# A change to a kernel

A Trainium2 kernel in raw Bass. Each change is traced through the code before it is run; then its result is given, and at the end why.

## The inputs

From the reference program:

~~~python
kernel_name = 'mk_adj_resnorm_d4_adj_256_d163e9'
~~~

The reference program's inputs, by name, type and shape:

~~~text
x: float32 [128, 64, 256]
adj: float32 [64, 64]
L0_gnn_W1: float32 [256, 128]
L0_gnn_b1: float32 [128]
L0_gnn_W2: float32 [128, 256]
L0_gnn_b2: float32 [256]
L1_gnn_Wg0: float32 [256, 256]
L1_gnn_bg0: float32 [256]
L1_gnn_Wg1: float32 [256, 256]
L1_gnn_bg1: float32 [256]
L1_gnn_Wih: float32 [4, 1024, 256]
L1_gnn_Whh: float32 [4, 1024, 256]
L1_gnn_bih: float32 [4, 1024]
L1_gnn_bhh: float32 [4, 1024]
L2_gnn_W1: float32 [512, 256]
L2_gnn_b1: float32 [512]
L2_gnn_g1: float32 [512]
L2_gnn_be1: float32 [512]
L2_gnn_W2: float32 [256, 512]
L2_gnn_b2: float32 [256]
L2_gnn_g2: float32 [256]
L2_gnn_be2: float32 [256]
L3_gnn_Wq: float32 [256, 128]
L3_gnn_bq: float32 [128]
L3_gnn_Wk: float32 [256, 128]
L3_gnn_bk: float32 [128]
L3_gnn_Wv: float32 [256, 128]
L3_gnn_bv: float32 [128]
L3_gnn_Wo: float32 [128, 256]
L3_gnn_bo: float32 [256]
L3_gnn_alpha: float32 []
L3_gnn_gamma: float32 []
~~~

## The kernel

This version passes the check below. Parts that the changes do not touch are left out, as marked.

~~~python
from collections import namedtuple
from contextlib import ExitStack
import concourse.bass as bass
import numpy as np
from concourse import mybir
F32, F32R = mybir.dt.float32, mybir.dt.float32r
ALU = mybir.AluOpType
ACT = mybir.ActivationFunctionType
AX_X = mybir.AxisListType.X
NODES = 64
LEAF = 16
LEAVES = NODES // LEAF
FIRST_SWEEPS = 2 * LEAF
MORE_SWEEPS = (LEAF, 27 * LEAF)
FIRST_NEWTON = 9
MORE_NEWTON = 20
EPS = 2.0 ** -24
TINY = 1e-33
BATCH, WIDTH = 128, 256
TOKENS = BATCH * NODES
TILE = 128
TILES = 4
GROUP = TILE * TILES
GROUPS = TOKENS // GROUP
KD = WIDTH // 128
HID0 = 128
HID2 = 512
FC2 = HID2 // 128
HEAD = 128
SKIPS = 4
NORM_EPS = 1e-5
MASKED = -1e9
def tables():
    r = np.arange(128)
    m, n = np.meshgrid(np.arange(NODES), np.arange(NODES), indexing="ij")
    k16 = np.arange(LEAF)
    cuts = [[LEAF - 1, 3 * LEAF - 1], [2 * LEAF - 1]]
    def merge_rows(level, off):
        width = 2 * LEAF << level
        return np.array([[row == cuts[level][lane // width] + off for lane in range(NODES)] for row in range(NODES)])
    every = {
        "ident": r[:, None] == r[None, :],
        "ident2": r[:, None] % NODES == np.arange(NODES)[None, :],
        "ones": np.ones((128, 128)),
        "step": np.tile(np.arange(128) > 63, (128, 1)),
        "spike": np.tile(np.arange(128) == 63, (128, 1)),
# ... lines 47 to 52 stand in the diff
        "cut": np.isin(np.arange(NODES), [LEAF - 1, 2 * LEAF - 1, 3 * LEAF - 1])[:, None],
        "cutnext": np.isin(np.arange(NODES), [LEAF, 2 * LEAF, 3 * LEAF])[:, None],
        "half": m // (2 * LEAF) == n // (2 * LEAF),
        "fold": np.arange(NODES)[:, None] % (2 * LEAF) == np.arange(2 * LEAF)[None, :],
        "pair": np.arange(NODES)[:, None] // LEAF % 2 == np.arange(2 * LEAF)[None, :] // LEAF,
        "last0": merge_rows(0, 0), "first0": merge_rows(0, 1),
        "last1": merge_rows(1, 0), "first1": merge_rows(1, 1),
    }
    at, parts, where = 0, [], {}
    for name, a in every.items():
        full = np.zeros((128, a.shape[1]), np.float32)
        full[:a.shape[0]] = a
        where[name] = (at, a.shape[0], a.shape[1])
        at += a.shape[1]
        parts.append(full)
    return np.concatenate(parts, 1), where
class Stage(ExitStack):
    def __init__(self, nc):
        super().__init__()
        self.nc, self.semaphores = nc, []
    def semaphore(self, name):
        self.semaphores.append(self.enter_context(self.nc.semaphore(name)))
        return self.semaphores[-1]
    def __exit__(self, *raised):
        if self.semaphores and not raised[0]:
            numbers = sorted(sem.num for sem in self.semaphores)
            starts = [n for n in numbers if n - 1 not in numbers]
            ends = [n + 1 for n in numbers if n + 1 not in numbers]
            with self.nc.Block() as block:
                @block.gpsimd
                def _(pool):
                    for start, end in zip(starts, ends):
                        pool.sem_clear(range(start, end))
        return super().__exit__(*raised)
def magnitude(dve, out, x):
    return dve.scalar_tensor_tensor(out, x, -1.0, x, ALU.mult, ALU.max)
class Count:
    def __init__(self):
        self.n = 0
    def one(self):
        self.n += 1
        return 1
def tridiagonalise(nc, ctx, t, sym, qT, ps, diag, sub, sup, load):
    N, STEPS, SPAN = NODES, NODES - 2, 8
    def sb(name, shape):
        return ctx.enter_context(nc.sbuf_tensor("td_" + name, shape, F32))
    def sem(name):
        return ctx.semaphore("td_" + name)
    rows = [sb(f"row{i}", [N, N]) for i in range(2)]
    mixed, own_n, minus_S = (sb(name, [N, N]) for name in ("mixed", "own_n", "minus_S"))
    turned = [sb(f"turned{i}", [N, N]) for i in range(2)]
    junk = [sb(f"junk{i}", [N, N]) for i in range(4)]
    names = ("norm2", "r_col", "half_sign", "signed2", "norm", "inv", "signed", "prod", "m", "inv_m", "inv_head", "tail2",
             "no_tail", "b", "beta", "b_beta", "uy", "factor", "u_col", "b_u", "b_p", "pu", "b_pu", "x")
    wide = {name: sb("c_" + name, [N, STEPS]) for name in names}
    ident, ones = t["ident"][0:N, 0:N], t["ones"][0:N, 0:1]
# ... lines 109 to 124 stand in the diff
        @block.vector
        def _(dve):
            tt, ts, stt, ttr = dve.tensor_tensor, dve.tensor_scalar, dve.scalar_tensor_tensor, dve.tensor_tensor_reduce
            done = Count()
            chain = [chains[-1]]
            count = {}
            def mark(*made):
                count[made] = done.n + 1
                return done.one()
            def after(*made):
                dve.wait_ge(chain[0], max(count[m] for m in made))
            def minus_update(i):
                e = i + 1
                dve.wait_ge(b_u_ready, i + 1)
                stt(minus_S[:, e:], p[i % 2][:, e:], col("b_u", i), sym[:, e:], ALU.mult,
                    ALU.subtract).then_inc(chain[0], mark("minus_S", i))
# ... lines 141 to 164 stand in the diff
                stt(col("x", i), col("b_u", i), col("b_pu", i), col("b_p", i), ALU.mult,
                    ALU.subtract).then_inc(chain[0], mark("x", i))
            def signed(i):
                dve.wait_ge(norm_ready, i + 1)
                dve.reciprocal(col("inv", i), col("norm", i)).then_inc(chain[0], mark("inv", i))
                if i == 0:
                    after(("half_sign", i))
                tt(col("signed2", i), col("norm2", i), col("half_sign", i),
                   ALU.mult).then_inc(chain[0], mark("signed2", i))
                tt(col("signed", i), col("norm", i), col("half_sign", i), ALU.mult).then_inc(chain[0], mark("signed", i))
                after(("signed2", i))
                tt(col("prod", i), col("signed2", i), col("inv", i), ALU.mult).then_inc(chain[0], mark("prod", i))
            def update(i):
                after(("x", i), ("minus_S", i))
                stt(sym[:, i + 1:], rows[i % 2][:, i + 1:], col("x", i), minus_S[:, i + 1:], ALU.mult,
                    ALU.subtract).then_inc(s_ready, 1)
            def m(i):
                after(("prod", i))
                tt(col("m", i), col("prod", i), col("signed", i), ALU.add).then_inc(m_ready, 1)
            def scalars(i):
                r, e = rows[i % 2], i + 1
                head = r[:, e:e + 1]
                dve.wait_ge(m_ready, i + 1)
                tt(head, col("m", i), head, ALU.add).then_inc(chain[0], mark("head", i))
                dve.wait_ge(no_tail_ready, i + 1)
                dve.reciprocal(col("inv_m", i), col("m", i)).then_inc(chain[0], mark("inv_m", i))
                after(("head", i))
                dve.reciprocal(col("inv_head", i), head).then_inc(chain[0], mark("inv_head", i))
                after(("inv_m", i))
                stt(col("b", i), col("tail2", i), 0.0, col("inv_m", i), ALU.is_gt,
                    ALU.mult).then_inc(chain[0], mark("b", i))
                dve.wait_ge(y_ready, i + 1)
                ttr(junk[2][:, e:], y[i % 2][:, e:], r[:, e:], 1.0, 0.0, ALU.mult, ALU.add,
                    col("uy", i)).then_inc(chain[0], mark("uy", i))
                after(("b", i), ("inv_head", i))
                tt(col("beta", i), col("b", i), col("inv_head", i), ALU.mult).then_inc(beta_ready, 1)
            def mix(i):
                e = i + 1
                dve.wait_ge(beta_ready, i + 1)
                tt(col("b_beta", i), col("b", i), col("beta", i), ALU.mult).then_inc(chain[0], mark("b_beta", i))
                if e < STEPS:
                    dve.wait_ge(own_n_ready, i + 1)
                    stt(mixed[:, e + 1:], y[i % 2][:, e + 1:], col("b", i), own_n[:, e + 1:], ALU.mult,
                        ALU.subtract).then_inc(chain[0], mark("mixed", i))
# ... lines 209 to 215 stand in the diff
                if i:
                    row(i)
                    b_pu(i - 1)
                    minus_update(i - 1)
# ... lines 220 to 226 stand in the diff
                m(i)
                scalars(i)
                mix(i)
                if i % SPAN == 0:
                    dve.wait_ge(chain[0], done.n)
                    chain[0], done.n = chains[i // SPAN], 0
                    count = dict.fromkeys(count, 0)
                pu(i)
            last = STEPS - 1
            after(("factor", last))
            b_pu(last)
            minus_update(last)
            x(last)
            update(last)
            dve.wait_ge(s_ready, STEPS + 1)
            ttr(junk[0][:, :], sym[:, :], ident, 1.0, 0.0, ALU.mult, ALU.add, diag).then_inc(chain[0], done.one())
            ttr(junk[1][:, :], sym[:, :], t["sup"][:, :], 1.0, 0.0, ALU.mult, ALU.add, sup).then_inc(begun, 1)
            dve.wait_ge(first_ready, 2)
            dve.tensor_copy(sub, own[0][:, 0:1]).then_inc(chain[0], done.one())
            dve.wait_ge(chain[0], done.n)
        @block.scalar
        def _(act):
            act.activation(warm[:, :], ones, ACT.Sqrt).then_inc(warm_ready, 1)
            act.wait_ge(warm_ready, 1)
            def turn(i):
                act.wait_ge(tq_ready, i + 1)
                act.wait_ge(b_u_ready, i + 1)
                if i >= 2:
                    act.wait_ge(q_ready, i - 1)
                act.activation(turned[i % 2][:, :], tq[i % 2], ACT.Copy, scale=col("b_u", i)).then_inc(turned_ready, 1)
            for i in range(STEPS):
# ... lines 258 to 267 stand in the diff
                act.wait_ge(m_ready, i + 1)
                act.activation(col("u_col", i), ident[:, e:e + 1], ACT.Identity, bias=col("r_col", i),
                               scale=col("m", i)).then_inc(u_ready, 1)
                if e < STEPS:
                    act.wait_ge(no_tail_ready, i + 1)
                    act.wait_ge(own_ready, i + 1)
                    act.activation(own_n[:, e + 1:], own[i % 2][:, e + 1:], ACT.Copy,
                                   scale=col("no_tail", i)).then_inc(own_n_ready, 1)
                act.wait_ge(u_ready, i + 1)
                act.wait_ge(beta_ready, i + 1)
# ... lines 278 to 284 stand in the diff
            def turn(i):
                if i:
                    pe.wait_ge(q_ready, i)
                else:
                    pe.wait_ge(begun, 1)
                pe.matmul(tq[i % 2], col("u_col", i).to_broadcast([N, N]), qT[:, :], start=True,
# ... lines 291 to 296 stand in the diff
                          stop=True).then_inc(y_ready, 1)
                if i + 1 < STEPS:
                    pe.matmul(own[i % 2], ident[:, e:e + 1].to_broadcast([N, N]), sym[:, :], start=True,
                              stop=True).then_inc(own_ready, 1)
                pe.wait_ge(u_ready, i + 1)
                pe.matmul(p[i % 2], col("u_col", i).to_broadcast([N, N]), sym[:, :], start=True,
                          stop=True).then_inc(p_ready, 1)
                pe.matmul(p_col[i % 2], sym[:, :], col("u_col", i), start=True, stop=True).then_inc(p_col_ready, 1)
                turn(i)
            pe.wait_ge(begun, 2)
            pe.matmul(own[0][:, 0:1], t["sup"][:, :], sup, start=True, stop=True).then_inc(first_ready, 1)
        @block.sync
        def _(sp):
            load(sp)
        @block.gpsimd
        def _(pool):
            for i in range(STEPS):
                pool.wait_ge(turned_ready, i + 1)
                pool.tensor_tensor(qT[:, :], qT[:, :], turned[i % 2][:, :], ALU.subtract).then_inc(q_ready, 1)
            pool.wait_ge(q_ready, STEPS)
def split_leaves(nc, ctx, t, ps, diag, sub, sup, leaf):
    def sb(name, shape):
        return ctx.enter_context(nc.sbuf_tensor("lf_" + name, shape, F32))
    N = NODES
    chain, cols_ready, rows_ready = (ctx.semaphore("lf_" + s)
                                     for s in ("chain", "cols_ready", "rows_ready"))
    col = sb("col", [N, 12])
    absub, abssup, most, unscale, tmp, d_cut = (col[:, i:i + 1] for i in range(6))
    absrows = sb("absrows", [N, 3, N])
    rows = ps[0:N, 0, 0:3 * N].rearrange("p (a n) -> p a n", a=3)
    cutrows = ps[0:N, 1, 0:2 * N].rearrange("p (a n) -> p a n", a=2)
    masked = sb("masked", [N, 2, N])
    natural = sb("natural", [N, 2, LEAF])
    ends = sb("ends", [N, 4])
    blend = sb("blend", [N, 3, LEAF])
    with nc.Block() as block:
        @block.vector
        def _(dve):
            done = Count()
            magnitude(dve, absub, sub).then_inc(chain, done.one())
            magnitude(dve, abssup, sup).then_inc(chain, done.one())
            dve.wait_ge(chain, done.n)
            magnitude(dve, tmp, diag).then_inc(chain, done.one())
            dve.wait_ge(chain, done.n)
            dve.tensor_tensor(d_cut, tmp, abssup, ALU.max).then_inc(chain, done.one())
            dve.wait_ge(chain, done.n)
            dve.tensor_copy(leaf["start"], d_cut).then_inc(cols_ready, 1)
            dve.wait_ge(rows_ready, 1)
            dve.tensor_reduce(most, rows[:, 0, :], AX_X, ALU.max).then_inc(chain, done.one())
            dve.wait_ge(chain, done.n)
            dve.tensor_copy(leaf["norm"], most).then_inc(chain, done.one())
            dve.reciprocal(unscale, most).then_inc(chain, done.one())
            dve.wait_ge(chain, done.n)
            for c in (diag, sub, sup, absub, abssup):
                dve.tensor_scalar(c, c, unscale, None, ALU.mult).then_inc(chain, done.one())
            dve.wait_ge(chain, done.n)
            dve.tensor_scalar(tmp, abssup, t["cut"][:, :], diag, ALU.mult, ALU.subtract).then_inc(chain, done.one())
            dve.wait_ge(chain, done.n)
            dve.tensor_scalar(d_cut, absub, t["cutnext"][:, :], tmp, ALU.mult, ALU.add).then_inc(chain, done.one())
# ... lines 356 to 374 left out
            dve.tensor_scalar(leaf["turn"], leaf["qr"], 2.0, -1.0, ALU.mult, ALU.add).then_inc(chain, done.one())
# ... lines 376 to 402 left out
        def _(pe):
            ident = t["ident"][0:N, 0:N]
            pe.wait_ge(cols_ready, 1)
            pe.matmul(rows[:, 0, :], leaf["start"].to_broadcast([N, N]), ident, start=True,
                      stop=True).then_inc(rows_ready, 1)
            pe.wait_ge(cols_ready, 2)
            pe.matmul(cutrows[:, 0, :], leaf["start"].to_broadcast([N, N]), ident, start=True, stop=True)
            pe.matmul(cutrows[:, 1, :], sup.to_broadcast([N, N]), ident, start=True, stop=True).then_inc(rows_ready, 1)
def sweep_leaves(nc, ctx, t, ps, leaf, x, big, w1, landed):
    N, L, n1, SPAN, BASE = NODES, LEAF, LEAF - 1, 4, 2
    def sb(name, *shape):
        return ctx.enter_context(nc.sbuf_tensor("sw_" + name, [N, *shape], F32))
    def sem(name):
        return ctx.semaphore("sw_" + name)
    d, z = leaf["d"], leaf["z"]
    names = ("ee", "es", "H2", "s4", "R", "dd", "thr", "ns", "pre", "hs", "hsR", "nv", "node", "eb", "dm1", "dm", "dnn", "ad1",
             "dxx", "ndx", "pp", "N2", "rY", "ppn", "ppx", "GX", "G", "x1", "tst", "nm", "eem", "eY", "up", "down",
             "q", "xx", "junk", "zp", "q1", "zero", "flip")
# ... lines 421 to 434 left out
    one = sb("one", 2)
# ... lines 436 to 442 left out
    begun, loop_chain, *after_round = (sem(s) for s in ("begun", "loop", *(f"round{i}" for i in range(len(MORE_SWEEPS)))))
# ... lines 444 to 455 left out
    with nc.Block() as block:
        @block.vector
        def _(dve):
            tt, ts, stt, scan = dve.tensor_tensor, dve.tensor_scalar, dve.scalar_tensor_tensor, dve.tensor_tensor_scan
            done = Count()
            chain = [begun]
            count = {}
            def mark(made):
                count[made] = done.n + 1
                return done.one()
# ... lines 466 to 470 left out
            def after(*made):
                reach(chain[0], max(count[m] for m in made))
# ... lines 473 to 478 left out
            def begin():
# ... lines 480 to 491 left out
                ts(E["junk"], leaf["e"][:, 0:n1], leaf["unit"], None, ALU.mult).then_inc(c, done.one())
                ts(E["xx"], leaf["e"][:, 0:n1], 0.0, 2.0, ALU.is_ge, ALU.mult).then_inc(c, done.one())
                dve.wait_ge(c, done.n)
                tt(E["ee"], E["junk"], E["junk"], ALU.mult).then_inc(c, mark("ee"))
                ts(E["es"], E["xx"], -1.0, None, ALU.add).then_inc(c, mark("es"))
                stt(E["dd"], d[:, 0:n1], EPS * EPS, d[:, 1:L], ALU.mult, ALU.mult).then_inc(c, done.one())
                tt(SH[1][:, 2, :], d[:, 0:n1], d[:, 1:L], ALU.subtract).then_inc(c, mark("H"))
# ... lines 499 to 501 left out
            def sweep(turn, before, following, last=None):
# ... lines 503 to 515 left out
                ts(E["hs"], SH[turn % 2][:, 2, :], 0.0, 0.5, ALU.is_ge, ALU.subtract).then_inc(chain[0], mark("hs"))
# ... lines 517 to 539 left out
                dve.tensor_tensor_reduce(E["junk"], st[:, 1:L], E["nv"], 1.0, 0.0, ALU.mult, ALU.add,
# ... lines 541 to 572 left out
                stt(V["ndx"], st[:, 0:L], nsig, V["dxx"], ALU.mult, ALU.subtract).then_inc(chain[0], mark("ndx"))
# ... lines 574 to 595 left out
                ts(sg[:, :], Pp[:, :], 0.0, 0.5, ALU.is_ge, ALU.subtract).then_inc(sg_ready, 1)
# ... lines 597 to 626 left out
                tt(d, V["G"], V["x1"], ALU.subtract).then_inc(chain[0], mark("d"))
# ... lines 628 to 637 left out
                tt(SH[following % 2][:, 2, :], d[:, 0:n1], d[:, 1:L], ALU.subtract).then_inc(chain[0], mark("H"))
# ... lines 639 to 660 left out
            def flips():
                next_chain(after_round[-1])
                dve.wait_ge(pool_done, 1)
                ts(E["junk"], SA[:, 2, :], leaf["turn"], 0.0, ALU.mult, ALU.is_ge).then_inc(chain[0], mark("right"))
# ... lines 665 to 667 left out
                stt(E["nv"], SA[:, 1, :], 0.0, E["junk"], ALU.is_ge, ALU.is_equal).then_inc(chain[0], mark("same"))
# ... lines 669 to 679 left out
            dve.wait_ge(begun, done.n)
# ... lines 681 to 705 left out
        def _(act):
# ... lines 707 to 709 left out
            def sweep(turn, before):
# ... lines 711 to 715 left out
                act.activation(V["dm"], V["dm1"], ACT.Identity, bias=1.0, scale=1.0).then_inc(dm_ready, 1)
                act.wait_ge(neb_ready, turn)
                act.activation(E["eb"], C1[:, 1, 1, BASE + 2:BASE + 1 + L], ACT.Copy, scale=-1.0).then_inc(eb_ready, 1)
# ... lines 719 to 722 left out
            def move_turned(g):
# ... lines 724 to 726 left out
                act.activation(xT[:, :, :], XT, ACT.Copy).then_inc(xt_moved, 1)
            def move_product(g):
                act.wait_ge(xw_ready, g + 1)
                act.activation(big[:, 0, g * GROUP:(g + 1) * GROUP], XW, ACT.Copy).then_inc(xw_moved, 1)
# ... lines 731 to 748 left out
        def _(pool):
# ... lines 750 to 755 left out
            def sweep(turn, before):
# ... lines 757 to 790 left out
                if before:
                    reach(q1_ready, before)
                    tt(z, V["q1"], CZ[:, 1, 1:L + 1], ALU.subtract).then_inc(z_ready, 1)
# ... lines 794 to 796 left out
            def turn_z(turn):
# ... lines 798 to 808 left out
                tt(z, V["q1"], CZ[:, 1, 1:L + 1], ALU.subtract).then_inc(z_ready, 1)
# ... lines 810 to 836 left out
        def _(pe):
            landed(pe)
            for g in range(GROUPS):
                if g:
                    pe.wait_ge(xt_moved, g)
                for k in range(KD):
                    for i in range(TILES):
                        mm = pe.transpose(XT[:, k, i * TILE:(i + 1) * TILE],
                                          x[:, g * TILES + i, k * 128:(k + 1) * 128], t["ident"][:, :])
# ... lines 846 to 857 left out
class Merge:
    def __init__(self, nc, ctx, t, ps, leaf, level):
# ... lines 860 to 862 left out
        self.own = t["fold"] if level == 0 else t["ident"][0:NODES, 0:NODES]
        wide = [NODES, self.width]
        (self.d, self.rel0, self.dd, self.right, self.z, self.zz2, self.inact, self.act, self.nearest, self.zz,
         self.guarded, self.rel, self.t1, self.p, self.zp, self.junk, self.za, self.zs, self.vec) = (
# ... lines 867 to 871 left out
        one = sb("one", [NODES, len(names) + FIRST_NEWTON])
# ... lines 873 to 877 left out
        (self.chain, self.loop, self.d_ready, self.z_ready, self.nact_ready, self.moving_ready, self.total_ready,
         self.vec_ready, self.n2_ready, self.vt_ready, self.vt_moved, self.root_ready, self.prod_ready) = (
            ctx.semaphore(f"mg{level}_" + s) for s in (
# ... lines 881 to 885 left out
        self.done = Count()
def join_leaves(nc, ctx, t, ps, leaf, lam, qT, m, splits, landed):
    N = NODES
# ... lines 889 to 893 left out
    def sem(name):
        return ctx.semaphore("jl_" + name)
# ... lines 896 to 902 left out
    junk = sb("junk", [N, N])
# ... lines 904 to 913 left out
    with nc.Block() as block:
        @block.vector
        def _(dve):
            tt, ts, stt, ttr = (dve.tensor_tensor, dve.tensor_scalar, dve.scalar_tensor_tensor,
# ... lines 918 to 924 left out
            def poles(g, lam):
# ... lines 926 to 929 left out
                ts(g.rel0[:, :], g.D, lam, None, ALU.subtract).then_inc(chain, done.one())
# ... lines 931 to 941 left out
            def interval(g, lam, rho, rho2):
# ... lines 943 to 950 left out
                ttr(g.junk[:, :], g.zz2[:, :], g.own[:, :], 1.0, 0.0, ALU.mult, ALU.add,
# ... lines 952 to 1002 left out
                ttr(g.zp[:, :], g.p[:, :], g.zz[:, :], 1.0, 0.0, ALU.mult, ALU.add, s["a"]).then_inc(chain, done.one())
                dve.wait_ge(chain, done.n)
                ttr(g.junk[:, :], g.zp[:, :], g.p[:, :], 1.0, 0.0, ALU.mult, ALU.add, s["b"]).then_inc(chain, done.one())
# ... lines 1006 to 1017 left out
                ts(g.rel[:, :], g.guarded[:, :], s["shift"], s["actc"], ALU.subtract, ALU.mult).then_inc(chain, done.one())
# ... lines 1019 to 1023 left out
                ts(g.keep[:, :], t["ident"][0:N, 0:N], s["nact"], None, ALU.mult).then_inc(g.nact_ready, 1)
                tt(s["org"], s["shift"], lam, ALU.add).then_inc(chain, done.one())
                dve.wait_ge(chain, done.n)
            def newton(g, u, u_next, chain, done):
# ... lines 1028 to 1032 left out
                ttr(g.zp[:, :], g.p[:, :], g.zz[:, :], 1.0, 0.0, ALU.mult, ALU.add, s["a"]).then_inc(chain, done.one())
                dve.wait_ge(chain, done.n)
                ttr(g.junk[:, :], g.zp[:, :], g.p[:, :], 1.0, 0.0, ALU.mult, ALU.add, s["b"]).then_inc(chain, done.one())
# ... lines 1036 to 1061 left out
            def vectors(g, u):
# ... lines 1063 to 1069 left out
                ttr(g.junk[:, :], g.vec[:, :], g.vec[:, :], 1.0, 0.0, ALU.mult, ALU.add,
# ... lines 1071 to 1092 left out
            ttr(junk[:, 0:LEAF], leaf["d"], t["unit"][:, :], 1.0, 0.0, ALU.mult, ALU.add,
# ... lines 1094 to 1113 left out
            ttr(junk[:, :], M0.PROD, coupleT[:, :], 1.0, 0.0, ALU.mult, ALU.add,
# ... lines 1115 to 1130 left out
            for rows in halves:
                dve.tensor_copy(m["spread"][rows, rows], U[rows, :]).then_inc(u_moved, 1)
# ... lines 1133 to 1135 left out
        def _(act):
            def root(g):
                act.wait_ge(g.vt_ready, 1)
                act.activation(g.vT[:, :], g.VT, ACT.Copy).then_inc(g.vt_moved, 1)
                act.wait_ge(g.n2_ready, 1)
                act.activation(g.s["nn"], g.s["n2b"], ACT.Sqrt).then_inc(g.root_ready, 1)
            for half in range(2):
                act.activation(twin[:, half, :], t["ident"][0:N, 0:N], ACT.Copy).then_inc(twin_ready, 1)
            act.wait_ge(zct_ready, 1)
            act.activation(zcT[:, :], ZCT, ACT.Copy).then_inc(zct_moved, 1)
            act.activation(minus[:, :], t["ident"][:, :], ACT.Copy, scale=-1.0).then_inc(minus_ready, 1)
            landed(act)
            for raw, high, _ in splits:
                act.activation(high.bitcast(F32R), raw, ACT.Copy).then_inc(high_ready, 1)
            for i, (_, _, low) in enumerate(splits):
                act.wait_ge(rest_ready, i + 1)
                act.activation(low.bitcast(F32R), REST, ACT.Copy).then_inc(rest_moved, 1)
            root(M0)
            act.wait_ge(wt_ready, 1)
            act.activation(wT[:, :], WT, ACT.Copy).then_inc(wt_moved, 1)
            root(M1)
            act.wait_ge(ut_ready, 1)
            for rows in halves:
                act.activation(m["spreadT"][rows, rows], UT[rows, :], ACT.Copy).then_inc(ut_moved, 1)
            act.wait_ge(ut_moved, 3)
        @block.tensor
        def _(pe):
            ident = t["ident"][0:N, 0:N]
# ... lines 1164 to 1166 left out
            def turn_vectors(g):
                pe.wait_ge(g.nact_ready, 1)
                pe.matmul(g.VT, g.own[:, :], g.keep[:, :], start=True, stop=False)
                pe.wait_ge(g.vec_ready, 1)
                pe.matmul(g.VT, g.vec[:, :], ident, start=False, stop=True).then_inc(g.vt_ready, 1)
# ... lines 1172 to 1179 left out
            pe.matmul(M0.D, lam_half[:, :], M0.own[:, :], start=True, stop=True).then_inc(M0.d_ready, 1)
            pe.transpose(ZCT, flat, ident).then_inc(zct_ready, 1)
            pe.wait_ge(couple_ready, 2)
            pe.transpose(CT, couple[:, 1, :], ident).then_inc(ct_ready, 1)
            pe.wait_ge(minus_ready, 1)
            for i, (raw, high, _) in enumerate(splits):
# ... lines 1186 to 1188 left out
                pe.matmul(REST, t["ident"][:, :], raw, start=True, stop=False)
# ... lines 1190 to 1196 left out
            pe.matmul(M1.D, lam1[:, :].to_broadcast([N, N]), ident, start=True, stop=True).then_inc(M1.d_ready, 1)
            pe.wait_ge(zrow_ready, 1)
            pe.matmul(M1.Z, zrow[:, :].to_broadcast([N, N]), ident, start=True, stop=True).then_inc(M1.z_ready, 1)
            pe.wait_ge(znt_ready, 1)
            pe.wait_ge(rest_moved, len(splits))
            pe.transpose(Z1, znT[:, :], ident).then_inc(z1_ready, 1)
# ... lines 1203 to 1210 left out
            pe.transpose(U, ut[:, :, :].rearrange("p a n -> p (a n)"), ident).then_inc(u_ready, 1)
# ... lines 1212 to 1215 left out
    N = NODES
# ... lines 1217 to 1229 left out
def block_diagonal(dve, chain, done, out, src):
    for half in range(2):
        rows = slice(NODES * half, NODES * (half + 1))
        dve.tensor_copy(out[rows, NODES * half:NODES * (half + 1)], src[rows, :]).then_inc(chain, done.one())
def prepare(nc, ctx, t, ps, m, adj, adjT, bg0, alpha, gamma, sym, landed):
    N = NODES
# ... lines 1236 to 1238 left out
    rows = sb("rows", [128, 4, N])
    names = ("outdeg", "indeg", "own", "deg", "live", "safe", "dinv", "deg2", "dinv2", "parent", "mix", "half")
    c = {name: cols[:, i:i + 1] for i, name in enumerate(names)}
    chain, deg_ready, dinv_ready, cols_ready, rows_ready, half_ready = (
        ctx.semaphore("pr_" + s) for s in (
# ... lines 1244 to 1246 left out
    with nc.Block() as block:
# ... lines 1248 to 1258 left out
        def _(pe):
            pe.wait_ge(cols_ready, 1)
            for i, name in enumerate(("dinv", "dinv2", "mix", "outdeg")):
                mm = pe.matmul(rowps[:, i, :], c[name][0:N, :].to_broadcast([N, 128]), t["ident"][0:N, 0:N],
# ... lines 1263 to 1265 left out
        def _(dve):
# ... lines 1267 to 1270 left out
            dve.tensor_tensor_reduce(work[:, :], adj[:, :], ident2[:, :], 1.0, 0.0, ALU.mult, ALU.add,
                                     c["own"]).then_inc(chain, done.one())
            dve.wait_ge(chain, done.n)
            ts(c["deg"], c["outdeg"], c["indeg"], c["own"], ALU.add, ALU.subtract).then_inc(chain, done.one())
# ... lines 1275 to 1285 left out
            dve.tensor_copy(rows[:, :, :], rowps).then_inc(chain, done.one())
            stt(lap[:, :], ident2[:, :], c["deg"], adj[:, :], ALU.mult, ALU.subtract).then_inc(chain, done.one())
            stt(lapT[:, :], ident2[:, :], c["deg"], adjT[:, :], ALU.mult, ALU.subtract).then_inc(chain, done.one())
# ... lines 1289 to 1292 left out
            stt(lap[:, :], lap[:, :], c["dinv"], rows[:, 0, :], ALU.mult, ALU.mult).then_inc(chain, done.one())
            stt(lapT[:, :], lapT[:, :], c["dinv"], rows[:, 0, :], ALU.mult, ALU.mult).then_inc(chain, done.one())
            stt(work[:, :], work[:, :], c["dinv2"], rows[:, 1, :], ALU.mult, ALU.mult).then_inc(chain, done.one())
# ... lines 1296 to 1301 left out
            tt(work[:, :], adjT[:, :], ident2[:, :], ALU.subtract).then_inc(chain, done.one())
            dve.wait_ge(chain, done.n)
            tt(work[:, :], work[:, :], rows[:, 2, :], ALU.mult).then_inc(chain, done.one())
# ... lines 1305 to 1314 left out
class CountedNorm:
    def __init__(self, nc, ctx, name, sums=None, memory=None, shared=None):
# ... lines 1317 to 1323 left out
        self.added, self.measured, self.var_ready, self.rstd_ready, self.half_ready, self.powered, self.written = (
            ctx.semaphore(name + s) for s in (
# ... lines 1326 to 1345 left out
        done = 2 * TILES * g
# ... lines 1347 to 1361 left out
    def normalise(self, act, g, out, tiles=range(TILES)):
        act.wait_ge(self.rstd_ready, g + 1)
        for i in tiles:
            act.activation(out[:, i, :], self.r(g)[:, i, :], ACT.Identity, bias=self.shift[:, i, :],
                           scale=self.rstd[:, i, :]).then_inc(self.written, 1)
# ... lines 1367 to 1375 left out
def spectral_and_mixing(nc, ctx, memory, ps, m, w, x, residual, big, first, biases, first_nodes):
    def sb(name, shape):
        return memory.enter_context(nc.sbuf_tensor("s_" + name, shape, F32))
    def sem(name):
        return ctx.semaphore("s_" + name)
# ... lines 1381 to 1396 left out
    STEPS = GROUPS + 4
# ... lines 1398 to 1403 left out
    def tensor(pe):
# ... lines 1405 to 1470 left out
        for s in range(STEPS - 1):
# ... lines 1472 to 1488 left out
    def scalar(act):
# ... lines 1490 to 1492 left out
        def move_mixed(g):
# ... lines 1494 to 1496 left out
            act.activation(mixed[:, :], MIXED, ACT.Copy).then_inc(uh_moved, 1)
        def move_a1(g):
# ... lines 1499 to 1501 left out
            act.activation(agg1[:, HIGH].bitcast(F32R), A1, ACT.Copy).then_inc(a1_moved, 1)
# ... lines 1503 to 1505 left out
        def move_b(g):
# ... lines 1507 to 1509 left out
            act.activation(agg2[:, HIGH].bitcast(F32R), B, ACT.Copy).then_inc(b_moved, 1)
# ... lines 1511 to 1513 left out
        for s in range(STEPS):
# ... lines 1515 to 1526 left out
    def vector(dve):
# ... lines 1528 to 1558 left out
        def low(g, moved, agg, psum, given):
            dve.wait_ge(moved, g + 1)
            dve.tensor_tensor(agg[:, LOW].bitcast(F32R), psum, agg[:, HIGH], ALU.subtract).then_inc(given, 1)
        for s in range(STEPS):
# ... lines 1563 to 1578 left out
    def gpsimd(pool):
# ... lines 1580 to 1584 left out
        def split_weights(g):
# ... lines 1586 to 1590 left out
            else:
                pool.wait_ge(split, half + 1)
                pool.tensor_tensor(low[:, at].bitcast(F32R), raw[:, at], high[:, at], ALU.subtract).then_inc(split, 1)
# ... lines 1594 to 1596 left out
        for g in range(GROUPS):
# ... lines 1598 to 1607 left out
            if g == 14:
                first_nodes.subtract(pool)
# ... lines 1610 to 1652 left out
class BatchNorm:
    def __init__(self, nc, ctx, semaphores, name, stats, chunks, bias, gain, shift, scale, offset):
# ... lines 1655 to 1657 left out
        self.scale, self.offset, self.per = scale, offset, chunks // 2
# ... lines 1659 to 1661 left out
        self.aggregated, self.chain, self.var_ready, self.power_ready = (
            [semaphores.semaphore(f"{name}{s}{i}") for i in range(2)] for s in (
# ... lines 1664 to 1677 left out
    def finish(self, eng, i, own_power=False):
# ... lines 1679 to 1684 left out
        eng.tensor_tensor(diff, self.bias[:, at], mean, ALU.subtract).then_inc(self.chain[i], 1)
# ... lines 1686 to 1688 left out
        eng.tensor_tensor(self.scale[:, at], var[:, :, 0], self.gain[:, at], ALU.mult).then_inc(self.chain[i], 1)
        eng.wait_ge(self.chain[i], 3)
        eng.tensor_tensor(diff, diff, self.scale[:, at], ALU.mult).then_inc(self.chain[i], 1)
# ... lines 1692 to 1695 left out
class FirstNodes:
    def __init__(self, big, nodes_in, chain, ready):
        self.cut, self.nodes_in, self.chain, self.ready = Windows(big, 1), nodes_in, chain, ready
# ... lines 1699 to 1703 left out
    def subtract(self, pool):
        pool.wait_ge(self.chain, KD)
        for k in range(KD):
            pool.tensor_tensor(self.part(k, 1).bitcast(F32R), self.cut.nodes(k, 0, 0), self.part(k, 0),
                               ALU.subtract).then_inc(self.chain, 1)
        pool.wait_ge(self.chain, 2 * KD)
        pool.sem_inc(self.ready, 1)
def lstm_and_widen(nc, ctx, memory, t, ps, m, big, x, sources, biases, kept, odd, nodes_in, even, w, wide,
# ... lines 1712 to 1716 left out
    I, FG, G, O = range(4)
# ... lines 1718 to 1726 left out
    raw_landed, raw_ready, raw_used, last_pass, wide_landed, wide_ready, odd_free = (
        ctx.semaphore("l_" + s) for s in ("raw_landed", "raw_ready", "raw_used", "last_pass", "wide_landed",
                                          "wide_ready", "odd_free"))
    gates_ready, banks_free, high_ready, low_ready, gates_moved, c_ready, t_ready, gates_used = (
        [ctx.semaphore(f"l_{s}{j}") for j in range(KD)] for s in (
            "gates_ready", "banks_free", "high_ready", "low_ready", "gates_moved", "c_ready", "t_ready", "gates_used"))
    nodes_used = [ctx.semaphore(f"l_nodes_used{i}") for i in range(2)]
    dve_chain, pool_chain, weights_ready = (
        ctx.semaphore("l_" + s) for s in ("dve_chain", "pool_chain", "weights_ready"))
    input_ready = [ctx.semaphore(f"l_input_ready{j}") for j in range(KD)]
    turned, a_ready, highed, lowed, f_ready, f_moved, f_seen, layer1_ready = (
        ctx.semaphore("j_" + s) for s in ("turned", "a_ready", "highed", "lowed", "f_ready", "f_moved", "f_seen",
# ... lines 1739 to 1749 left out
    def low_of(eng, p, at, src):
        high, low = (weights[p][part][:, bass.ds(at, src.shape[1])] for part in PARTS)
        return eng.tensor_tensor(low.bitcast(F32R), src, high, ALU.subtract)
    def high_nodes(eng, cut, k, u, step, slot):
        return eng.tensor_copy(cut.windows(nodes_in[:, slot, HIGH, k, :]).bitcast(F32R), cut.nodes(k, u, step))
    def low_nodes(eng, cut, k, u, step, slot):
        return eng.tensor_tensor(cut.windows(nodes_in[:, slot, LOW, k, :]).bitcast(F32R), cut.nodes(k, u, step),
                                 cut.windows(nodes_in[:, slot, HIGH, k, :]), ALU.subtract)
# ... lines 1758 to 1761 left out
    with nc.Block() as block:
# ... lines 1763 to 1803 left out
        def _(pe):
# ... lines 1805 to 1808 left out
            def turn(g):
                if g == EARLY:
                    pe.wait_ge(banks_free[0], 1)
                elif g > EARLY:
                    pe.wait_ge(ln.added, g)
                if g == GROUPS - GROUPS // cuts[SKIPS].rounds:
                    pe.wait_ge(layer1_ready, KD)
                T = turn_banks(g)
                for k in range(KD):
                    for i in range(TILES):
                        at = g * GROUP + i * TILE
                        mm = pe.transpose(T[:, i, k * 128:(k + 1) * 128], big[:, k, at:at + TILE], t["ident"][:, :])
                mm.then_inc(turned, 1)
# ... lines 1822 to 1923 left out
        def _(act):
            spectral.scalar(act)
            spectral.stored(act)
            def high(g):
                act.wait_ge(a_ready, g + 1)
                act.activation(agg[:, g % 2, HIGH].bitcast(F32R), A, ACT.Copy).then_inc(highed, 1)
            def keep(g, c):
# ... lines 1931 to 1933 left out
                act.activation(kept_chunk(big, x, g, c), F[:, c, :], ACT.Copy).then_inc(f_moved, 1)
# ... lines 1935 to 2001 left out
        def _(dve):
# ... lines 2003 to 2010 left out
            def low(g):
                dve.wait_ge(highed, g + 1)
                dve.tensor_tensor(agg[:, g % 2, LOW].bitcast(F32R), A, agg[:, g % 2, HIGH],
                                  ALU.subtract).then_inc(lowed, 1)
# ... lines 2015 to 2024 left out
            for cut in cuts.values():
# ... lines 2026 to 2043 left out
                def new_state(u, step, j):
# ... lines 2045 to 2055 left out
                    return dve.tensor_tensor(low.bitcast(F32R), h_full[:, j, 0:n], high, ALU.subtract)
# ... lines 2057 to 2096 left out
        def _(pool):
# ... lines 2098 to 2128 left out
            for cut in cuts.values():
# ... lines 2130 to 2133 left out
                if cut.p == SKIPS:
# ... lines 2135 to 2142 left out
                    for _, at, parts in wide:
                        pool.tensor_tensor(parts[:, LOW, :].bitcast(F32R), raw[:, at:at + MATRIX // 2],
                                           parts[:, HIGH, :], ALU.subtract).then_inc(pool_chain, done.one())
# ... lines 2146 to 2157 left out
def normalised_products(nc, ctx, ps, w, x, normed, big, stats, first_bn, bn, h, load):
    def sem(name):
        return ctx.semaphore("n_" + name)
# ... lines 2161 to 2192 left out
    def relu(act, g, chunks=range(FC2)):
        for c in chunks:
# ... lines 2195 to 2197 left out
            act.activation(f, f, ACT.Relu, bias=first_bn.offset[:, c:c + 1],
                           scale=first_bn.scale[:, c:c + 1]).then_inc(relu_ready, 1)
    def ahead(act):
        relu(act, 0, range(first_bn.per))
    def scalar(act):
        relu(act, 0, range(first_bn.per, FC2))
        relu(act, 1)
        for g in range(GROUPS):
# ... lines 2206 to 2208 left out
            if g < LAST:
                act.activation(group(big, g), O[g % 2], ACT.Copy).then_inc(o_moved, 1)
            else:
                for j in range(KD):
                    act.wait_ge(o_seen, KD * g + j + 1)
                    act.activation(group(big, g)[:, j, :], O[g % 2][:, j, :], ACT.Copy).then_inc(o_moved, 1)
# ... lines 2215 to 2224 left out
    def vector(dve):
        def low(g):
            for c in range(FC2):
                dve.wait_ge(highed, FC2 * g + c + 1)
                dve.tensor_tensor(h[:, g % 2, LOW, c, :].bitcast(F32R), kept_chunk(big, x, g, c),
                                  h[:, g % 2, HIGH, c, :], ALU.subtract).then_inc(lowed, 1)
# ... lines 2231 to 2275 left out
def attention(nc, ctx, memory, tensors, t, ps, m, w, x, big, kept, bn, out, landed, moved, back):
    def sem(name):
        return ctx.semaphore("a_" + name)
# ... lines 2279 to 2296 left out
    S = ps[:, 7, 0:TILES * NODES].rearrange("p (a n) -> p a n", a=TILES)
# ... lines 2298 to 2303 left out
    STEPS = GROUPS + 3
# ... lines 2305 to 2309 left out
    def tensor(pe):
        def turn(g):
            if g >= 2:
                pe.wait_ge(v_moved, 2 * (g - 1))
            for k in range(KD):
                pe.wait_ge(h_moved, KD * g + k + 1)
                for i in range(TILES):
                    mm = pe.transpose(T[:, i, k * 128:(k + 1) * 128], h[:, k, i * TILE:(i + 1) * TILE],
                                      t["ident"][:, :])
            mm.then_inc(t_ready, 1)
        def join_weights():
            landed(pe)
            moved(pe)
            for k in range(KD):
                mm = pe.transpose(WVT[:, k * 128:(k + 1) * 128], w["wv"][:, k, :], t["ident"][:, :])
# ... lines 2325 to 2389 left out
        def turn_x3(g):
            if g:
                pe.wait_ge(qk_moved, 2 * g)
            for i in range(TILES):
                pe.wait_ge(ln1.written, TILES * g + i + 1)
                for k in range(KD):
                    mm = pe.transpose(XT[:, k, i * TILE:(i + 1) * TILE], x[:, g * TILES + i, k * 128:(k + 1) * 128],
                                      t["ident"][:, :])
            mm.then_inc(xt_ready, 1)
        join_weights()
        for s in range(STEPS):
# ... lines 2401 to 2416 left out
    def scalar(act):
        def fetch(g):
            if g:
                act.wait_ge(t_ready, g)
            for k in range(KD):
                if g == 0:
                    bn.given(act, k)
                act.activation(h[:, k, :], group(big, g)[:, k, :], ACT.Identity, bias=bn.offset[:, k:k + 1],
                               scale=bn.scale[:, k:k + 1]).then_inc(h_moved, 1)
                if g == 0 and k == 0:
                    join_weights()
        def join_weights():
            act.wait_ge(weights_ready, 2)
            act.activation(wvo[:, HIGH].rearrange("p k n -> p (k n)").bitcast(F32R), WVO,
                           ACT.Copy).then_inc(weights_moved, 1)
        def high_xT(g):
# ... lines 2433 to 2435 left out
            act.activation(xT[:, HIGH].bitcast(F32R), XT, ACT.Copy).then_inc(xt_high, 1)
# ... lines 2437 to 2445 left out
        def move_e(g):
# ... lines 2447 to 2449 left out
            act.activation(eT[:, :, :], ET, ACT.Copy).then_inc(et_moved, 1)
# ... lines 2451 to 2458 left out
        act.activation(wvT[:, :, :].rearrange("p k n -> p (k n)"), WVT, ACT.Copy).then_inc(weights_moved, 1)
        fetch(0)
        for s in range(STEPS):
# ... lines 2462 to 2477 left out
    def vector(dve):
# ... lines 2479 to 2484 left out
        def join_weights():
            dve.wait_ge(weights_moved, 2)
            dve.tensor_tensor(wvo[:, LOW].rearrange("p k n -> p (k n)").bitcast(F32R), WVO,
                              wvo[:, HIGH].rearrange("p k n -> p (k n)"), ALU.subtract).then_inc(weights_summed, 1)
            dve.tensor_tensor(bvo[:, :], BVO, w["bo"][:, :], ALU.add).then_inc(weights_summed, 1)
            dve.wait_ge(weights_summed, 3)
        def low_xT(g):
            dve.wait_ge(xt_high, g + 1)
            dve.tensor_tensor(xT[:, LOW].bitcast(F32R), XT, xT[:, HIGH], ALU.subtract).then_inc(xt_low, 1)
        def softmax(g):
# ... lines 2495 to 2504 left out
            dve.tensor_tensor(s3[:, :, :], s2[:, :, :], top[:, :, :].to_broadcast(wide),
                              ALU.subtract).then_inc(soft, 1)
# ... lines 2507 to 2537 left out
        dve.tensor_tensor(fin1T[:, :], m["finT"][:, :], t["ident"][:, :], ALU.add).then_inc(weights_summed, 1)
        join_weights()
        for s in range(STEPS):
# ... lines 2541 to 2555 left out
    def gpsimd(pool):
# ... lines 2557 to 2563 left out
        for i, (parts, source) in enumerate(pairs):
            pool.wait_ge(prepared, i + 2)
            pool.tensor_tensor(parts[:, LOW].bitcast(F32R), source[:, :, :], parts[:, HIGH],
                               ALU.subtract).then_inc(prepared, 1)
        bn.finish(pool, 0, own_power=True)
        bn.power(pool, 1)
        for s in range(STEPS):
# ... lines 2571 to 2584 left out
def kernel_body(nc, x_in, adj_in, adjT_in, tab_in, W, out, where):
    with Stage(nc) as ctx:
# ... lines 2587 to 2591 left out
        ps = ctx.enter_context(nc.psum_tensor("ps", [128, 8, 512], F32))
        tab = sb("tab", [128, tab_in.shape[1]])
        t = {name: tab[0:rows, at:at + width] for name, (at, rows, width) in where.items()}
# ... lines 2595 to 2616 left out
        begun = ctx.semaphore("begun")
        def by_rows(name):
            return W[name].rearrange("(k p) n -> p k n", p=128)
        with ExitStack() as second:
# ... lines 2621 to 2650 left out
            with Stage(nc) as first:
# ... lines 2652 to 2657 left out
                with nc.Block() as block:
                    @block.sync
                    def _(sp):
                        for rows in halves:
                            sp.dma_start(adj[rows, :], adj_in).then_inc(loaded, 16)
# ... lines 2663 to 2666 left out
                    def _(act):
                        for rows in halves:
                            act.dma_start(adjT[rows, :], adjT_in).then_inc(loaded, 16)
# ... lines 2670 to 2673 left out
                    def _(dve):
                        names = ("spread", "spreadT", "mixT", "hatT", "finT")
                        for name in names:
                            dve.memset(m[name][:, :], 0.0).then_inc(begun, 1)
                        dve.wait_ge(begun, len(names))
# ... lines 2679 to 2742 left out
~~~

## The check

Each version is built for the chip and then run in the instruction-level simulator with its race detector on. The run must end, and the outputs must be finite and agree with the reference within bounds. A version can fail by a data race, a semaphore race, a deadlock, NaN or inf, wrong values, a read of memory that it has not written, or a refusal by the build. The simulator fills memory that was never written with NaN and refuses most reads of bytes that still belong to an earlier tile.

## Change 1, to the kernel above

~~~diff
--- before.py
+++ after.py
@@ -47,6 +47,7 @@
         "below": m > n + 1,
         "sub": m == n + 1,
         "sup": n == m + 1,
+        "upto": n <= m,
         "leaf": m // LEAF == n // LEAF,
         "unit": k16[None, :] == np.arange(NODES)[:, None] % LEAF,
         "flip": k16[None, :] == LEAF - 1 - np.arange(NODES)[:, None] % LEAF,
@@ -109,16 +110,18 @@
     warm = sb("warm", [N, 1])
     y, own, p = ([ps[0:N, 2 * a + i, 0:N] for i in range(2)] for a in range(3))
     p_col = [ps[0:N, 6, i:i + 1] for i in range(2)]
+    turned_row = [ps[0:N, 6, 2 + i:3 + i] for i in range(2)]
     tq = [ps[0:N, 7, i * N:(i + 1) * N] for i in range(2)]
     chains = [sem(f"chain{i}") for i in range(-(-STEPS // SPAN) + 1)]
     (norm2_ready, r_col_ready, norm_ready, tail2_ready, no_tail_ready, m_ready, b_u_ready, u_ready,
      y_ready, own_ready, p_ready, p_col_ready, s_ready, tq_ready, turned_ready, q_ready, first_ready, warm_ready,
-     begun, beta_ready, own_n_ready, b_p_ready) = (
+     begun, beta_ready, own_n_ready, b_p_ready, row_ready, turned_row_ready) = (
         sem(s) for s in (
             "norm2_ready", "r_col_ready", "norm_ready", "tail2_ready", "no_tail_ready", "m_ready",
             "b_u_ready", "u_ready", "y_ready", "own_ready", "p_ready", "p_col_ready", "s_ready", "tq_ready",
             "turned_ready", "q_ready", "first_ready", "warm_ready", "begun", "beta_ready", "own_n_ready",
-            "b_p_ready"))
+            "b_p_ready", "row_ready",
+            "turned_row_ready"))
     def col(name, i):
         return wide[name][:, i:i + 1]
     with nc.Block() as block:
@@ -141,24 +144,20 @@
             def row(i):
                 after(("factor", i - 1), ("mixed", i - 1))
                 stt(rows[i % 2][:, i + 1:], rows[(i - 1) % 2][:, i + 1:], col("factor", i - 1), mixed[:, i + 1:], ALU.mult,
-                    ALU.subtract).then_inc(chain[0], mark("row", i))
+                    ALU.subtract).then_inc(row_ready, 1)
             def pu(i):
                 dve.wait_ge(p_ready, i + 1)
                 stt(col("pu", i), p[i % 2][:, i + 1:i + 2], col("m", i), col("uy", i), ALU.mult,
                     ALU.add).then_inc(chain[0], mark("pu", i))
             def norm2(i):
                 r, e = rows[i % 2], i + 1
-                after(("row", i))
+                dve.wait_ge(row_ready, i + 1)
                 ttr(junk[0][:, e:], r[:, e:], r[:, e:], 1.0, TINY, ALU.mult, ALU.add,
                     col("norm2", i)).then_inc(norm2_ready, 1)
                 ts(col("half_sign", i), r[:, e:e + 1], 0.0, -0.5, ALU.is_ge, ALU.add).then_inc(chain[0], mark("half_sign", i))
             def b_pu(i):
                 after(("pu", i))
                 tt(col("b_pu", i), col("pu", i), col("beta", i), ALU.mult).then_inc(chain[0], mark("b_pu", i))
-            def r_col(i):
-                r, e = rows[i % 2], i + 1
-                ttr(junk[1][:, e:], r[:, e:], ident[:, e:], 1.0, 0.0, ALU.mult, ALU.add,
-                    col("r_col", i)).then_inc(r_col_ready, 1)
             def x(i):
                 after(("b_pu", i))
                 dve.wait_ge(b_p_ready, i + 1)
@@ -209,7 +208,9 @@
                 after(("b_beta", i))
                 tt(col("factor", i), col("uy", i), col("b_beta", i), ALU.mult).then_inc(chain[0], mark("factor", i))
             dve.wait_ge(first_ready, 1)
-            dve.tensor_copy(rows[0][:, 1:], own[1][:, 1:]).then_inc(chain[0], mark("row", 0))
+            dve.memset(rows[0][:, 0:1], 0.0).then_inc(chain[0], done.one())
+            dve.memset(rows[1][:, 0:2], 0.0).then_inc(chain[0], done.one())
+            dve.tensor_copy(rows[0][:, 1:], own[1][:, 1:]).then_inc(row_ready, 1)
             dve.tensor_copy(qT[:, :], ident).then_inc(begun, 1)
             dve.sem_inc(s_ready, 1)
             for i in range(STEPS):
@@ -220,7 +221,6 @@
                 norm2(i)
                 if i:
                     x(i - 1)
-                r_col(i)
                 if i:
                     update(i - 1)
                 signed(i)
@@ -258,10 +258,11 @@
                 r, e = rows[i % 2], i + 1
                 act.wait_ge(norm2_ready, i + 1)
                 act.activation(col("norm", i), col("norm2", i), ACT.Sqrt).then_inc(norm_ready, 1)
+                act.wait_ge(turned_row_ready, i + 1)
+                act.activation(col("r_col", i), turned_row[i % 2], ACT.Copy,
+                               scale=t["upto"][0:N, e:e + 1]).then_inc(r_col_ready, 1)
                 act.activation(junk[3][:, e + 1:], r[:, e + 1:], ACT.Square,
                                accum_out=col("tail2", i)).then_inc(tail2_ready, 1)
-                if i >= 1:
-                    turn(i - 1)
                 act.wait_ge(tail2_ready, i + 1)
                 act.activation(col("no_tail", i), col("tail2", i), ACT.Relu, bias=1.0,
                                scale=-3e38).then_inc(no_tail_ready, 1)
@@ -278,7 +279,7 @@
                 act.activation(col("b_u", i), col("u_col", i), ACT.Copy, scale=col("beta", i)).then_inc(b_u_ready, 1)
                 act.wait_ge(p_col_ready, i + 1)
                 act.activation(col("b_p", i), p_col[i % 2], ACT.Copy, scale=col("beta", i)).then_inc(b_p_ready, 1)
-            turn(STEPS - 1)
+                turn(i)
         @block.tensor
         def _(pe):
             pe.matmul(own[1], ident[:, 0:1].to_broadcast([N, N]), sym[:, :], start=True, stop=True).then_inc(first_ready, 1)
@@ -291,6 +292,9 @@
                           stop=True).then_inc(tq_ready, 1)
             for i in range(STEPS):
                 e = i + 1
+                pe.wait_ge(row_ready, i + 1)
+                pe.matmul(turned_row[i % 2], rows[i % 2][:, :], ident[:, 0:1], start=True,
+                          stop=True).then_inc(turned_row_ready, 1)
                 pe.wait_ge(r_col_ready, i + 1)
                 pe.wait_ge(s_ready, i + 1)
                 pe.matmul(y[i % 2], col("r_col", i).to_broadcast([N, N]), sym[:, :], start=True,
~~~

### Trace

Step 1. The hunks in order.
- Tables: adds "upto" (n <= m), 64 more fp32 columns, 256 bytes per partition of `tab`.
- PSUM names: adds `turned_row`, bank 6 columns 2 and 3, beside `p_col` in columns 0 and 1. Adds semaphores `row_ready` and `turned_row_ready`.
- DVE: `row(i)` now increments `row_ready` and not the chain; `norm2` waits on it; the function `r_col` goes.
- DVE start: two memsets of `rows[0][:, 0:1]` and `rows[1][:, 0:2]`; the first row copy increments `row_ready`.
- DVE loop: the call `r_col(i)` goes.
- ACT: `r_col` is now a Copy of `turned_row[i % 2]` scaled by `upto[:, e]`; `turn(i - 1)` moves from the middle of trip i to `turn(i)` at the end of trip i.
- PE: a new matmul from `rows[i % 2][:, :]` into `turned_row[i % 2]`, before y(i).

Step 2. Is the value right? The matmul gives out[m] = sum over k of rows[k, m] * ident[k, 0] = rows[0, m]. Every partition of `rows` holds the same row, because `own` comes from a broadcast stationary operand. So partition m receives the row's element m. The old code gave r[m] for m >= e and 0 below. With indexing "ij", m is the table row, so `upto[m, e]` is 1 exactly for m >= e. For e = 1 partition 0 gets 0; for e = 62 only partitions 62 and 63 stay. The values agree.

Step 3. Can a masked element be NaN, since NaN times 0 stays NaN? At i = 0, `rows[0]` has column 0 from the memset and 1: from the copy. At i = 1, `rows[1]` has columns 0 and 1 from the memset and 2: from `row(1)`. At i = 2, columns 1 and 2 of `rows[0]` keep values of trip 0. The same holds to i = 61. Every byte that the matmul reads has a writer.

Step 4. Operands: an fp32 [64, 64] stationary with a [64, 1] moving operand into one PSUM column is the shape of the `p_col` matmul. ACT reads PSUM and a [64, 1] SBUF scale, both reachable. 256 bytes of table growth is small, and the total cannot be formed from the printed lines.

Step 5. Chain counts. `mark` records done.n + 1, and the two memsets use `done.one()`, so each chain increment still has one count. `("row", i)` leaves the dictionary, and its printed waiter in `norm2` becomes `dve.wait_ge(row_ready, i + 1)`. At the end of trip 0 the wait on done.n includes both memsets. `row_ready` grows by one per trip, first from the copy, then from `row(1)` to `row(61)`; values 1 to 62 match the waits. `r_col_ready` now has ACT as its only incrementer.

Step 6. Can the moved `turn` stop the machine? ACT turn(i) waits `tq_ready` >= i + 1. PE turn(i) waits `q_ready` >= i, which needs Pool's step i - 1 and `turned_ready` >= i, from ACT turn(i - 1) in the earlier trip. At i = 0 it waits `begun` instead. ACT's wait for `turned_row_ready` i + 1 needs `row_ready` i + 1 from DVE, whose `row(i)` waits only for factor and mixed of i - 1. There is no cycle.

Step 7. The new PE read against DVE writers of `rows`. PE reads all columns of `rows[i % 2]` after `pe.wait_ge(row_ready, i + 1)`. Which later write touches them? `scalars(i)` has `tt(head, col("m", i), head, ALU.add)` with `head = r[:, e:e + 1]`, the very element r[e] that the reflector needs unmodified. Must that write follow the matmul?
Trip 0, DVE: copy, row_ready = 1; norm2(0); signed(0) waits `norm_ready` 1; m(0); `dve.wait_ge(m_ready, 1)`; head write to column 1 of `rows[0]`.
Trip 0, ACT: Sqrt, norm_ready = 1, and only afterwards `act.wait_ge(turned_row_ready, 1)`.
The path to the head write is norm2, norm, signed, m. None of it waits for `turned_row_ready` or `r_col_ready`. The wait on `no_tail_ready`, which does follow `r_col` on ACT, stands after the head write. The wait on `y_ready` stands later still. So nothing orders the PE read of `rows[0][:, 1]` before the DVE write.

Step 8. Was this hazard closed before? The old `r_col` read the row on DVE itself, ahead of `m(i)`, whose `m_ready` DVE waits for before the head write, and ACT's Square reads only `r[:, e + 1:]`, which leaves head out. The change moved the read to PE, which that wait does not cover, and no new wait was added for it.

Step 9. A middle trip, i = 5. PE turn(4), then wait `row_ready` 6, then the matmul. ACT turn(4) now waits `tq_ready` 5 before norm(5), so norm(5) follows PE's turn(4); but the new matmul comes after turn(4) on PE and is not covered. The DVE head write of trip 5 again waits only for m. The pair is unordered on every trip, i = 61 included.

Step 10. Bank 6. PE writes `turned_row[i % 2]` there, while ACT reads `p_col[(i - 1) % 2]` of the same bank for `b_p`(i - 1). PE waits for `row_ready` i + 1. `row(i)` needs factor and mixed of i - 1, and stands before `x(i - 1)`, the one that waits `b_p_ready`. So from i = 1 the write is not held behind ACT's read either. The Trainium skill's PSUM page says that two engines in the same bank and quadrant collide even at different columns. The reverse side, PE's `p_col`(i) against ACT's `r_col`(i) read, closes: PE waits for `r_col_ready` before y and `u_ready` before `p_col`.

Step 11. `tq`: PE turn(i) waits `q_ready` i, which follows ACT's turn(i - 1) through Pool, so bank 7 stays safe. Start flags in bank 6 clear bits only, and no group there accumulates over several matmuls.

Step 12. Weighing. The arithmetic, initial values and semaphore counts hold up. Two unordered pairs remain: the PE read of the row against the head write, present from trip 0, and the bank 6 pair from trip 1. Timing might keep the values right, since the matmul is likely to start early, but no wait establishes the order. The forecast is that the race detector reports a data race, first on `rows[0]` column 1.

Verdict before the run: it fails with a data race (chance of passing: 4 in 100).

### Result

The version failed with a data race.

~~~text
RaceCondition: Single-core race (core 0)
WRITE(td_row0) without proper synchronization with prior op READ(td_row0) which is PE instruction #6, but this WRITE is only synchronized with PE instructions through #5.
Prior Instruction I-4099 :  PE Matmult wait:S[td_row_ready]>=1 out=[dt.float32@ps_set+3074:[[4096, 64], [1, 1]]] in=[dt.float32@tab_set:[[1314, 64], [1, 1]], dt.float32@td_row0_set:[[64, 64], [1, 64]]] start_tensor_calc=True stop_tensor_calc=True tile_size=(64, 64) tile_position=(0, 0)  update:S[td_turned_row_ready]++1
Current Instruction I-191 : DVE TensorTensor wait:S[td_m_ready]>=1 out=[dt.float32@td_row0_set+1:[[64, 64], [1, 1]]] in=[dt.float32@td_c_m_set:[[62, 64], [1, 1]], dt.float32@td_row0_set+1:[[64, 64], [1, 1]]] op=AluOpType.add  update:S[td_chain8]++1
~~~

## Trying a fix

Step 7 found it: PE instruction #6 reads `td_row0` for `turned_row[0]`, while I-191, the head write at `td_row0_set+1`, waits only for `td_m_ready`. Step 10's bank 6 pair also stays open. Each needs its own wait: `turned_row_ready` on DVE, `b_p_ready` on PE.

~~~diff
--- before.py
+++ after.py
@@ -185,4 +185,5 @@
                 head = r[:, e:e + 1]
                 dve.wait_ge(m_ready, i + 1)
+                dve.wait_ge(turned_row_ready, i + 1)
                 tt(head, col("m", i), head, ALU.add).then_inc(chain[0], mark("head", i))
                 dve.wait_ge(no_tail_ready, i + 1)
@@ -294,4 +295,6 @@
                 e = i + 1
                 pe.wait_ge(row_ready, i + 1)
+                if i:
+                    pe.wait_ge(b_p_ready, i)
                 pe.matmul(turned_row[i % 2], rows[i % 2][:, :], ident[:, 0:1], start=True,
                           stop=True).then_inc(turned_row_ready, 1)
~~~

The head write now follows the matmul of its trip, and the matmul follows ACT's read of `p_col` of the trip before. No cycle appears: `b_p`(i - 1) needs only work of trip i - 1, and the matmul needs nothing behind the head write. No increment is added, so counts hold. ACT's own read of `r_col` is covered by its `tail2_ready` wait. The remaining risk is a race or wrong value hidden by the first stop; a pass is likely. Chance of passing: 90 in 100.

The patched version passed the check.

The run confirms that the detector accepts the patched version in the simulator; it was not run on a chip. The patch cures the race by true order. It gives up the matmul's overlap with the head write and with ACT's `b_p` of the trip before. Waiting on `r_col_ready` before the head write would also close the race, with more order. No run tested either hunk without the other, so the need of the `b_p_ready` hunk rests on the code and on the rule for a PSUM bank and quadrant, not on a run.

## Why change 1 failed

The rule, from the message, is that a write must be synchronized with another engine's prior read of the same bytes. Before the change `r_col(i)` read the row on DVE ahead of `m(i)`, whose `m_ready` DVE waits for before the head write, and ACT and PE did not read column e of `rows`.

A chip has the same hazard: the Trainium skill's architecture overview calls unsynced concurrent access to the same memory real. If DVE wrote first, `r_col` would hold the head with m added. No run shows how often timing would allow that.

The trace in hindsight. Step 7 decided it: it found no wait on the matmul ahead of the head write, and it named the column and trip of the message. Recounted: `row_ready` reaches 62 (one copy plus `row(1)` to `row(61)`), and `e` ends at 62. Step 10's second pair follows from the code, but no run reported it: the first stopped earlier, and the patched version orders it through `b_p_ready`. That version also supports steps 2 to 6 on values, initial bytes, operands, counts and progress, in the simulator.

To carry over. When a read moves from the engine that later overwrites the operand in place to another engine, look for a wait that puts that overwrite behind the new reader's completion. When a new PSUM column joins a bank, check the other engine's accesses to that whole bank and quadrant.
